# Per-slot drain semaphores replace the shared summed/copied counters between DVE, ACT and PE

A Trainium2 kernel in raw Bass, reviewed for correctness before it was run.

## The reference

~~~python
import numpy as np
import jax
import jax.numpy as jnp
def _softmax(x, axis=-1):
    return jax.nn.softmax(x, axis=axis)
def _gelu(x):
    return jax.nn.gelu(x, approximate=True)
def _silu(x):
    return jax.nn.silu(x)
def _sigmoid(x):
    return jax.nn.sigmoid(x)
def _layernorm(x, axis=-1, eps=1e-05):
    m = jnp.mean(x, axis=axis, keepdims=True)
    v = jnp.var(x, axis=axis, keepdims=True)
    return (x - m) / jnp.sqrt(v + eps)
def _scatter_add(tgt, idx, src, axis=0):
    return tgt.at[idx].add(src)
def _segment_sum(src, seg, n):
    return jax.ops.segment_sum(src, seg, n)
kernel_name = 'mk_cond_resid_d1_seqx_r2_f87d8e'
def setup_inputs(seed: int=0):
    np.random.seed(seed)
    _w = jnp.asarray
    def _rec_inputs():
        import jax
        import jax.numpy as jnp
        _rk = jax.random.key(seed)
        x = -7.109e-05 + 0.9999 * jax.random.normal(jax.random.fold_in(_rk, 1), (128, 128, 1024), jnp.float32)
        _lenS = 128 - jax.random.randint(jax.random.fold_in(_rk, 7), (128,), 0, max(1, 128 // 4) + 1, jnp.int32)
        _lenS2 = 128 - jax.random.randint(jax.random.fold_in(_rk, 8), (128,), 0, max(1, 128 // 4) + 1, jnp.int32)
        itok_B_0_7 = jax.random.randint(jax.random.fold_in(_rk, 11), (128,), 0, 8, jnp.int32)
        return (x, itok_B_0_7)
    x, itok_B_0_7 = _rec_inputs()
    def _L0_cond_setup():
        import jax, jax.numpy as jnp
        import numpy as np
        B, C, D, T, N_SUBJECTS = (128, 128, 128, 1024, 8)
        key = jax.random.key(seed)
        kx, ks, kw = jax.random.split(key, 3)
        x = jax.random.normal(kx, (B, C, T), dtype=jnp.float32)
        subjects = jax.random.randint(ks, (B,), 0, N_SUBJECTS, dtype=jnp.int64)
        weights = jax.random.normal(kw, (N_SUBJECTS, C, D), dtype=jnp.float32) * (1.0 / C ** 0.5)
        return {'x': x, 'subjects': subjects, 'weights': weights}
    _L0_cond_all = _L0_cond_setup()
    _L0_cond_in = {k: v for k, v in _L0_cond_all.items() if k in ('weights',)}
    del _L0_cond_all
    return {'x': x, 'itok_B_0_7': itok_B_0_7, 'L0_cond_weights': _L0_cond_in['weights']}
def reference(x, itok_B_0_7, L0_cond_weights):
    import jax
    import jax.numpy as jnp
    def _L0_cond_ref(x, subjects, weights):
        import jax, jax.numpy as jnp
        import numpy as np
        B, C, D, T, N_SUBJECTS = (128, 128, 128, 1024, 8)
        w = weights[subjects]
        out = jnp.einsum('bct,bcd->bdt', x, w)
        return out
    x = x + _L0_cond_ref(x, itok_B_0_7, L0_cond_weights)
    return x
_drawn_inputs = setup_inputs
def setup_inputs(seed=0):
    import zlib
    import numpy as np
    out = dict(_drawn_inputs(seed))
    spreads = {}
    factors = {}
    for name, (base, spread) in spreads.items():
        noise = np.random.default_rng([zlib.crc32(name.encode()), seed]).standard_normal(out[name].shape)
        drawn = base * np.exp(spread * noise) if base else spread * noise
        out[name] = jnp.asarray(drawn.astype(out[name].dtype))
    for name, factor in factors.items():
        out[name] = (out[name] * factor).astype(out[name].dtype)
    return out
~~~

## The kernel before

This version passed the check below.

~~~python
import numpy as np
import concourse.bass as bass
from concourse import mybir
from contextlib import ExitStack
PSUM_BANK_COLS = 512
DMA_INC = 16
SLOTS = 12
PAIR = 2
LOADS_AHEAD = 4
PICK_AHEAD = 4
PRODUCTS = 2
def subject_residual_kernel(nc, x, subjects, weights, out):
    f32, i32 = mybir.dt.float32, mybir.dt.int32
    B, C, T = x.shape
    S, _, D = weights.shape
    assert C == D == nc.NUM_PARTITIONS
    H, R = C // 2, 2
    TILES = B // 2
    LAPS, REST = divmod(TILES, SLOTS)
    assert LAPS and SLOTS % PRODUCTS == 0 and REST % PRODUCTS == 0 and REST == PICK_AHEAD > PRODUCTS
    PAIRS, PAIR_SLOTS = TILES // PAIR, SLOTS // PAIR
    assert SLOTS % PAIR == 0 and REST % PAIR == 0 and LOADS_AHEAD < PAIR_SLOTS
    BANKS = T // PSUM_BANK_COLS
    SINGLE = (*range(PAIR), *range(TILES - REST, TILES))
    SUBJECT_ROWS = 16
    def stores(pairs, place):
        return sum(PAIR if (pair * PAIR_SLOTS + place) * PAIR in SINGLE else 1 for pair in range(pairs))
    LOW, HIGH = slice(0, H), slice(H, C)
    EVEN, ODD = slice(0, H), slice(H, D)
    EVENS, ODDS = slice(0, S, 2), slice(1, S, 2)
    add = mybir.AluOpType.add
    x_of_pair = x.rearrange("(n j a) (h r) t -> n (a h) j (r t)", j=PAIR, a=2, r=R)
    out_of_pair = out.rearrange("(n j a) (h r) t -> n (a h) j (r t)", j=PAIR, a=2, r=R)
    with ExitStack() as ctx:
        x_ring = ctx.enter_context(nc.sbuf_tensor("x_ring", [C, SLOTS, R, T], f32))
        weight_halves = ctx.enter_context(nc.sbuf_tensor("weight_halves", [C, S // 2, R, D], f32))
        weight_bank = ctx.enter_context(nc.sbuf_tensor("weight_bank", [C, S, R, D], f32))
        weight_ring = ctx.enter_context(nc.sbuf_tensor("weight_ring", [C, SLOTS, R, D], f32))
        eye = ctx.enter_context(nc.sbuf_tensor("eye", [C, H], f32))
        subject_row = ctx.enter_context(nc.sbuf_tensor("subject_row", [SUBJECT_ROWS, B], i32))
        product = [[ctx.enter_context(nc.psum_tensor(f"product{i}_{a}", [D, T], f32)) for a in range(2)]
                   for i in range(PRODUCTS)]
        subjects_in = ctx.enter_context(nc.semaphore("subjects_in"))
        clamped = ctx.enter_context(nc.semaphore("clamped"))
        weights_in = ctx.enter_context(nc.semaphore("weights_in"))
        eye_zero = ctx.enter_context(nc.semaphore("eye_zero"))
        eye_low = ctx.enter_context(nc.semaphore("eye_low"))
        eye_high = ctx.enter_context(nc.semaphore("eye_high"))
        bank_low = ctx.enter_context(nc.semaphore("bank_low"))
        eyes_added = ctx.enter_context(nc.semaphore("eyes_added"))
        bank_high = ctx.enter_context(nc.semaphore("bank_high"))
        x_in = [ctx.enter_context(nc.semaphore(f"x_in{s}")) for s in range(PAIR_SLOTS)]
        x_out = [ctx.enter_context(nc.semaphore(f"x_out{s}")) for s in range(PAIR_SLOTS)]
        picked = ctx.enter_context(nc.semaphore("picked"))
        multiplied = ctx.enter_context(nc.semaphore("multiplied"))
        summed = ctx.enter_context(nc.semaphore("summed"))
        copied = ctx.enter_context(nc.semaphore("copied"))
        block = ctx.enter_context(nc.Block())
        @block.sync
        def _(sp):
            sp.dma_start(weight_halves[:, :, :, :],
                         weights.rearrange("(i a) (h r) d -> (a h) i (r d)", a=2, r=R)).then_inc(weights_in, DMA_INC)
            for pair in range(PAIRS):
                lap, place = divmod(pair, PAIR_SLOTS)
                if lap:
                    sp.wait_ge(x_out[place], stores(lap, place) * DMA_INC)
                elif place >= LOADS_AHEAD:
                    sp.wait_ge(x_in[place - LOADS_AHEAD], DMA_INC)
                sp.dma_start(x_ring[:, place * PAIR:(place + 1) * PAIR, :, :], x_of_pair[pair]).then_inc(x_in[place], DMA_INC)
        @block.gpsimd
        def _(pool):
            pool.memset(eye[:, :], 0.0).then_inc(eye_zero, 1)
            pool.wait_ge(eye_zero, 1)
            for begin, made in ((0, eye_low), (H, eye_high)):
                half = slice(begin, begin + H)
                pool.affine_select(eye[half, :], eye[half, :], pattern=[[-1, H]], base=0, channel_multiplier=1,
                                   compare_op=mybir.AluOpType.not_equal, fill=1.0).then_inc(made, 1)
        @block.vector
        def _(dve):
            def bank(half, source, subjects_of):
                return dve.tensor_copy(
                    weight_bank[half, subjects_of, :, :].rearrange("h i r (q k) -> h i r q k", q=2),
                    weight_halves[source, :, :, :].rearrange("h i r (k q) -> h i r q k", q=2))
            def add_eye(half, row, columns):
                cells = weight_bank[half, :, row, columns]
                return dve.tensor_tensor(cells, cells, eye[half, :].rearrange("h (s k) -> h s k", s=1).broadcast_to(
                    (H, S, H)), add)
            def subjects_of(tile):
                _, numbers = nc.values_load_multi_w_load_instructions(
                    subject_row[0:1, tile * 2:(tile + PICK_AHEAD) * 2], engines=(mybir.EngineType.DVE,), min_val=0,
                    max_val=S - 1, skip_runtime_bounds_check_because="DVE has clamped subject_row to 0 .. S - 1")
                return numbers
            def pick(slot, numbers):
                for subject, half in zip(numbers, (LOW, HIGH)):
                    done = dve.tensor_copy(weight_ring[half, slot, :, :], weight_bank[half, bass.ds(subject, 1), :, :])
                return done
            def sums(tile, slot):
                low, high = product[slot % PRODUCTS]
                dve.wait_ge(multiplied, tile + 1)
                dve.tensor_tensor(x_ring[LOW, slot, 0, :], low[LOW, :], x_ring[LOW, slot, 0, :], add)
                dve.tensor_tensor(x_ring[HIGH, slot, 1, :], high[HIGH, :], x_ring[HIGH, slot, 1, :], add).then_inc(summed, 1)
            dve.sem_inc(summed, PRODUCTS)
            dve.wait_ge(subjects_in, DMA_INC)
            dve.tensor_scalar(subject_row[0:1, :], subject_row[0:1, :], 0, S - 1, mybir.AluOpType.max,
                              mybir.AluOpType.min).then_inc(clamped, 1)
            dve.wait_ge(weights_in, DMA_INC)
            bank(LOW, LOW, EVENS)
            bank(LOW, HIGH, ODDS).then_inc(bank_low, 1)
            dve.wait_ge(eye_low, 1)
            dve.wait_ge(bank_low, 1)
            add_eye(LOW, 1, ODD)
            dve.wait_ge(eye_high, 1)
            dve.wait_ge(bank_high, 1)
            add_eye(HIGH, 0, EVEN).then_inc(eyes_added, 1)
            dve.wait_ge(eyes_added, 1)
            dve.wait_ge(clamped, 1)
            numbers = subjects_of(0)
            for tile in range(PICK_AHEAD):
                pick(tile, numbers[tile * 2:tile * 2 + 2]).then_inc(picked, 1)
            for tile in range(TILES):
                sums(tile, tile % SLOTS)
                ahead = tile + PICK_AHEAD
                if ahead < TILES:
                    if ahead % PICK_AHEAD == 0:
                        numbers = subjects_of(ahead)
                    own = ahead % PICK_AHEAD * 2
                    pick(ahead % SLOTS, numbers[own:own + 2])
        @block.scalar
        def _(act):
            def bank(half, source, subjects_of):
                return act.copy(
                    weight_bank[half, subjects_of, :, :].rearrange("h i r (q k) -> h i r q k", q=2),
                    weight_halves[source, :, :, :].rearrange("h i r (k q) -> h i r q k", q=2))
            def cross(tile, slot):
                low, high = product[slot % PRODUCTS]
                act.wait_ge(multiplied, tile + 1)
                act.copy(x_ring[LOW, slot, 1, :], low[HIGH, :])
                act.copy(x_ring[HIGH, slot, 0, :], high[LOW, :]).then_inc(copied, 1)
            def whole(tile):
                act.wait_ge(copied, tile + (PRODUCTS + 1))
                act.wait_ge(summed, tile + (PRODUCTS + 1))
            act.dma_start(subject_row[:, :], subjects.rearrange("(one b) -> one b", one=1).broadcast_to(
                (SUBJECT_ROWS, B))).then_inc(subjects_in, DMA_INC)
            act.sem_inc(copied, PRODUCTS)
            act.wait_ge(weights_in, DMA_INC)
            bank(HIGH, LOW, EVENS)
            bank(HIGH, HIGH, ODDS).then_inc(bank_high, 1)
            for tile in range(TILES):
                slot = tile % SLOTS
                place, j = divmod(slot, PAIR)
                cross(tile, slot)
                if tile in SINGLE:
                    whole(tile)
                    act.dma_start(out_of_pair[tile // PAIR, :, j, :], x_ring[:, slot, :, :]).then_inc(x_out[place], DMA_INC)
                elif j == PAIR - 1:
                    whole(tile)
                    act.dma_start(out_of_pair[tile // PAIR], x_ring[:, place * PAIR:(place + 1) * PAIR, :, :]).then_inc(
                        x_out[place], DMA_INC)
            for place in reversed(range(PAIR_SLOTS)):
                act.wait_ge(x_out[place], DMA_INC * stores(LAPS + (place < REST // PAIR), place))
        @block.tensor
        def _(pe):
            def multiply(tile, slot, landed):
                pe.wait_ge(summed, tile + 1)
                pe.wait_ge(copied, tile + 1)
                if slot % PAIR == 0:
                    pe.wait_ge(x_in[slot // PAIR], landed)
                for n in range(BANKS):
                    cols = slice(n * PSUM_BANK_COLS, (n + 1) * PSUM_BANK_COLS)
                    for r in range(R):
                        for a, half in enumerate((LOW, HIGH)):
                            last = pe.matmul(product[slot % PRODUCTS][a][:, cols], weight_ring[half, slot, r, :],
                                             x_ring[half, slot, r, cols], start=r == 0, stop=r == R - 1,
                                             tile_position=(a * H, 0))
                last.then_inc(multiplied, 1)
            pe.wait_ge(picked, PRODUCTS)
            with pe.Fori(0, LAPS) as lap:
                for slot in range(SLOTS):
                    multiply(lap * SLOTS + slot, slot, lap * DMA_INC + DMA_INC)
            for slot in range(REST):
                multiply(LAPS * SLOTS + slot, slot, DMA_INC * (LAPS + 1))
def kernel(x, itok_B_0_7, L0_cond_weights):
    import concourse.bacc as bacc
    from concourse.bass_utils import run_bass_kernel_spmd
    nc = bacc.Bacc("TRN2", target_bir_lowering=False, num_devices=1)
    arrays = {"x": np.ascontiguousarray(x), "subjects": np.ascontiguousarray(itok_B_0_7),
              "weights": np.ascontiguousarray(L0_cond_weights)}
    given = [nc.dram_tensor(name, a.shape, mybir.dt.from_np(a.dtype), kind="ExternalInput").ap()
             for name, a in arrays.items()]
    out = nc.dram_tensor("out", arrays["x"].shape, mybir.dt.float32, kind="ExternalOutput").ap()
    subject_residual_kernel(nc, *given, out)
    return run_bass_kernel_spmd(nc, [arrays], core_ids=[0]).results[0]["out"]
~~~

## The change

The change gives PE and the storing ACT queue a single semaphore per ring slot that says a tile's product has been fully taken out of PSUM. DVE collects ACT's half by waiting on `copied`, then raises `drained[slot]`, normally on the LOW weight pick that follows the sums. PE then needs one wait per tile instead of two, with a threshold that is just `lap + 1`, and ACT needs one wait before a store. Slots 10 and 11 start with one credit so that the first two multiplies may begin.

~~~diff
--- before.py
+++ after.py
@@ -52,10 +52,10 @@
         x_in = [ctx.enter_context(nc.semaphore(f"x_in{s}")) for s in range(PAIR_SLOTS)]
         x_out = [ctx.enter_context(nc.semaphore(f"x_out{s}")) for s in range(PAIR_SLOTS)]
         picked = ctx.enter_context(nc.semaphore("picked"))
         multiplied = ctx.enter_context(nc.semaphore("multiplied"))
-        summed = ctx.enter_context(nc.semaphore("summed"))
         copied = ctx.enter_context(nc.semaphore("copied"))
+        drained = [ctx.enter_context(nc.semaphore(f"drained{s}")) for s in range(SLOTS)]
         block = ctx.enter_context(nc.Block())
         @block.sync
         def _(sp):
             sp.dma_start(weight_halves[:, :, :, :],
@@ -89,18 +89,17 @@
                 _, numbers = nc.values_load_multi_w_load_instructions(
                     subject_row[0:1, tile * 2:(tile + PICK_AHEAD) * 2], engines=(mybir.EngineType.DVE,), min_val=0,
                     max_val=S - 1, skip_runtime_bounds_check_because="DVE has clamped subject_row to 0 .. S - 1")
                 return numbers
-            def pick(slot, numbers):
-                for subject, half in zip(numbers, (LOW, HIGH)):
-                    done = dve.tensor_copy(weight_ring[half, slot, :, :], weight_bank[half, bass.ds(subject, 1), :, :])
-                return done
+            def pick(half, slot, subject):
+                return dve.tensor_copy(weight_ring[half, slot, :, :], weight_bank[half, bass.ds(subject, 1), :, :])
             def sums(tile, slot):
                 low, high = product[slot % PRODUCTS]
                 dve.wait_ge(multiplied, tile + 1)
                 dve.tensor_tensor(x_ring[LOW, slot, 0, :], low[LOW, :], x_ring[LOW, slot, 0, :], add)
-                dve.tensor_tensor(x_ring[HIGH, slot, 1, :], high[HIGH, :], x_ring[HIGH, slot, 1, :], add).then_inc(summed, 1)
-            dve.sem_inc(summed, PRODUCTS)
+                dve.tensor_tensor(x_ring[HIGH, slot, 1, :], high[HIGH, :], x_ring[HIGH, slot, 1, :], add)
+            for slot in range(SLOTS - PRODUCTS, SLOTS):
+                dve.sem_inc(drained[slot], 1)
             dve.wait_ge(subjects_in, DMA_INC)
             dve.tensor_scalar(subject_row[0:1, :], subject_row[0:1, :], 0, S - 1, mybir.AluOpType.max,
                               mybir.AluOpType.min).then_inc(clamped, 1)
             dve.wait_ge(weights_in, DMA_INC)
@@ -115,17 +114,24 @@
             dve.wait_ge(eyes_added, 1)
             dve.wait_ge(clamped, 1)
             numbers = subjects_of(0)
             for tile in range(PICK_AHEAD):
-                pick(tile, numbers[tile * 2:tile * 2 + 2]).then_inc(picked, 1)
+                pick(LOW, tile, numbers[tile * 2])
+                pick(HIGH, tile, numbers[tile * 2 + 1]).then_inc(picked, 1)
             for tile in range(TILES):
-                sums(tile, tile % SLOTS)
+                slot = tile % SLOTS
+                sums(tile, slot)
                 ahead = tile + PICK_AHEAD
                 if ahead < TILES:
                     if ahead % PICK_AHEAD == 0:
                         numbers = subjects_of(ahead)
                     own = ahead % PICK_AHEAD * 2
-                    pick(ahead % SLOTS, numbers[own:own + 2])
+                    dve.wait_ge(copied, tile + 1)
+                    pick(LOW, ahead % SLOTS, numbers[own]).then_inc(drained[slot], 1)
+                    pick(HIGH, ahead % SLOTS, numbers[own + 1])
+                else:
+                    dve.wait_ge(copied, tile + 1)
+                    dve.sem_inc(drained[slot], 1)
         @block.scalar
         def _(act):
             def bank(half, source, subjects_of):
                 return act.copy(
@@ -136,13 +142,12 @@
                 act.wait_ge(multiplied, tile + 1)
                 act.copy(x_ring[LOW, slot, 1, :], low[HIGH, :])
                 act.copy(x_ring[HIGH, slot, 0, :], high[LOW, :]).then_inc(copied, 1)
             def whole(tile):
-                act.wait_ge(copied, tile + (PRODUCTS + 1))
-                act.wait_ge(summed, tile + (PRODUCTS + 1))
+                lap, slot = divmod(tile, SLOTS)
+                act.wait_ge(drained[slot], lap + (2 if slot >= SLOTS - PRODUCTS else 1))
             act.dma_start(subject_row[:, :], subjects.rearrange("(one b) -> one b", one=1).broadcast_to(
                 (SUBJECT_ROWS, B))).then_inc(subjects_in, DMA_INC)
-            act.sem_inc(copied, PRODUCTS)
             act.wait_ge(weights_in, DMA_INC)
             bank(HIGH, LOW, EVENS)
             bank(HIGH, HIGH, ODDS).then_inc(bank_high, 1)
             for tile in range(TILES):
@@ -159,11 +164,10 @@
             for place in reversed(range(PAIR_SLOTS)):
                 act.wait_ge(x_out[place], DMA_INC * stores(LAPS + (place < REST // PAIR), place))
         @block.tensor
         def _(pe):
-            def multiply(tile, slot, landed):
-                pe.wait_ge(summed, tile + 1)
-                pe.wait_ge(copied, tile + 1)
+            def multiply(slot, lap, landed):
+                pe.wait_ge(drained[slot - PRODUCTS], lap + 1)
                 if slot % PAIR == 0:
                     pe.wait_ge(x_in[slot // PAIR], landed)
                 for n in range(BANKS):
                     cols = slice(n * PSUM_BANK_COLS, (n + 1) * PSUM_BANK_COLS)
@@ -175,11 +179,11 @@
                 last.then_inc(multiplied, 1)
             pe.wait_ge(picked, PRODUCTS)
             with pe.Fori(0, LAPS) as lap:
                 for slot in range(SLOTS):
-                    multiply(lap * SLOTS + slot, slot, lap * DMA_INC + DMA_INC)
+                    multiply(slot, lap, lap * DMA_INC + DMA_INC)
             for slot in range(REST):
-                multiply(LAPS * SLOTS + slot, slot, DMA_INC * (LAPS + 1))
+                multiply(slot, LAPS, DMA_INC * (LAPS + 1))
 def kernel(x, itok_B_0_7, L0_cond_weights):
     import concourse.bacc as bacc
     from concourse.bass_utils import run_bass_kernel_spmd
     nc = bacc.Bacc("TRN2", target_bir_lowering=False, num_devices=1)
~~~

## The check

The check is the build for the chip, then a run in the instruction-level simulator with its race detector on. The run must end, and the outputs must be finite and agree with the reference within bounds. The ways it can end:

A. it passes
B. a data race: two accesses to the same memory (SBUF, PSUM or DRAM) that nothing orders, a PSUM bank conflict among them
C. a semaphore race: a wait that different increments can meet, or an increment or clear that is not ordered with a wait and can change what the wait sees
D. deadlock or hang: instructions wait on each other for ever, whether the build finds the cycle, the simulator stops, or the run times out
E. NaN or inf turns up in an output or on the way
F. wrong values: finite, but they differ from the reference by more than the check allows
G. a read of memory that was never written or still holds another tile's data, or an access out of bounds
H. the build refuses the kernel: no space, an operand or instruction that the hardware rules do not allow, or a check of the builder such as low-precision accumulation
I. the chip stops the program with an error

## The review, before the run

Sizes: TILES = 64, LAPS = 5, REST = 4, PAIR_SLOTS = 6. PSUM holds four [128, 1024] fp32 products, which is all eight banks. `SINGLE` is tiles 0, 1 and 60 to 63.

**Counts on `drained`.**
- PE waits `drained[slot - PRODUCTS]` for `lap + 1`. Slots 0 and 1 index -2 and -1, which are slots 10 and 11.
- Those two get one credit from `dve.sem_inc(drained[slot], 1)` before the loop. At lap 0 the credit meets the wait. At lap 5, `drained[10]` needs 6 and has 1 + 5.
- Slot 2 at lap 5 needs `drained[0]` >= 6, from tiles 0, 12, 24, 36, 48 and 60.
- `whole` asks for `lap + 2` on slots 10 and 11 and `lap + 1` elsewhere. These match.

**Counts on `copied`.** The initial credit is gone, and DVE waits `tile + 1` for the tile's own cross copies. No reader with the old offset remains, and no use of `summed` is left.

**Deadlock.** ACT's `cross(tile)` needs only `multiplied`. DVE's iteration needs `multiplied` and that cross. `whole(tile)` needs DVE's iteration of the same tile. PE needs tile - 2. There is no cycle.

**Weight ring.** `pick` for tile + 4 overwrites the slot of tile - 8, already multiplied. Through tile 61, PE's wait follows an engine-carried increment later than both halves of that tile's pick. Tiles 0 and 1 are covered by `picked`.

**Products and x_ring, tiles 0 to 59.** `pick(LOW, ahead % SLOTS, numbers[own]).then_inc(drained[slot], 1)` is an engine instruction behind both sums in DVE's FIFO. Its completion therefore covers the sums, the same reliance the earlier version had in `bank` and `sums`. ACT's copies are covered through `dve.wait_ge(copied, tile + 1)`. DVE and ACT read different partition halves of each product bank.

**Products and x_ring, tiles 60 to 63.** This is the place to trust least. With no pick left, the code runs:

`dve.wait_ge(copied, tile + 1)`
`dve.sem_inc(drained[slot], 1)`

The second tensor_tensor in `sums` has lost its `.then_inc(summed, 1)`, so nothing reports when the last sums finish. The Trainium skill's PSUM page says that sequencer instructions wait only for earlier instructions to be dispatched, so an increment on one is no completion signal. Its VectorE page lists a semaphore op among the instructions the sequencer handles alone. The `copied` wait proves only that ACT has finished.

The timing is close. By the VectorE page's cycle table, two 1024-column fp32 adds from PSUM take about 2 × (120 + 1024)/0.96 ≈ 2.4 µs. ACT's two copies take about 2 × (172 + 1024)/1.2 ≈ 2.0 µs, so `copied` can arrive while the second add still runs.

Three pairs are then unordered:
- ACT's store of tile 60 reads `x_ring[:, 0, :, :]` while DVE may still write `x_ring[HIGH, 0, 1, :]`. Tiles 61 to 63 are alike.
- PE's multiply of tiles 62 and 63 writes `product[0]` and `product[1]` while DVE may still read `high[HIGH, :]` of tiles 60 and 61.
- `pick(HIGH, ...)` for tile 63 follows the last engine-carried increment, so PE's read of that weight half rests only on the bare increment of tile 61.

The pre-loop `sem_inc` calls are harmless, because no earlier work depends on them. The forecast turns on whether the race detector separates a sequencer increment from engine completion. The kernel's own same-engine waits on `clamped`, `bank_low` and `eyes_added` suggest that issue order alone is not enough.

**Other points found safe.**
- About 36 semaphores are used.
- `lap + 1` is a simpler register expression than the old one.
- Increments to one `drained` semaphore from the engine and the sequencer are twelve tiles apart and ordered through `multiplied`.
- Shapes, dtypes, matmul flags and numerics are unchanged.

Chances: A 0.27, B 0.62, C 0.03, D 0.02, E 0.01, F 0.03, G 0.01, H 0.01, I 0.00.

Forecast: B

## The result

The version failed with a data race.

~~~text
RaceCondition: Single-core race (core 0)
READ(x_ring) without proper synchronization with prior op WRITE(x_ring) which is DVE instruction #254, but this READ is only synchronized with DVE instructions through #252. The current op is SDMA packets on HWDGE queue of Activation (qActDynamicHW) engines 0,1,2,3,4,5,6,7,8,9,10,11,12,13,14,15 (#32 on engine 0).
Prior Instruction I-1677 : DVE TensorTensor wait:S[multiplied]>=61 out=[dt.float32@x_ring_set:[[24576, 64], [1, 1024]]] in=[dt.float32@product0_0_set:[[1024, 64], [1, 1024]], dt.float32@x_ring_set:[[24576, 64], [1, 1024]]] op=AluOpType.add 
Current Instruction I-1948 : ACT DMACopy wait:S[drained0]>=6 out=[dt.float32@out_set+15728640:[[2048, 128], [1, 2048]]] in=[dt.float32@x_ring_set:[[24576, 128], [1, 2048]]] queue=qActDynamicHW mode=Copy oob_is_err=True cce_op=AluOpType.bypass single_packet=False ant_dge_precooked=True  update:S[x_out0]+=16
~~~

## The repair

A later version passed the same check. Against the failing version:

~~~diff
--- before.py
+++ after.py
@@ -92,11 +92,12 @@
                 return numbers
             def pick(half, slot, subject):
                 return dve.tensor_copy(weight_ring[half, slot, :, :], weight_bank[half, bass.ds(subject, 1), :, :])
-            def sums(tile, slot):
-                low, high = product[slot % PRODUCTS]
+            def sum_low(tile, slot):
                 dve.wait_ge(multiplied, tile + 1)
-                dve.tensor_tensor(x_ring[LOW, slot, 0, :], low[LOW, :], x_ring[LOW, slot, 0, :], add)
-                dve.tensor_tensor(x_ring[HIGH, slot, 1, :], high[HIGH, :], x_ring[HIGH, slot, 1, :], add)
+                dve.tensor_tensor(x_ring[LOW, slot, 0, :], product[slot % PRODUCTS][0][LOW, :], x_ring[LOW, slot, 0, :], add)
+            def sum_high(slot):
+                return dve.tensor_tensor(x_ring[HIGH, slot, 1, :], product[slot % PRODUCTS][1][HIGH, :],
+                                         x_ring[HIGH, slot, 1, :], add)
             for slot in range(SLOTS - PRODUCTS, SLOTS):
                 dve.sem_inc(drained[slot], 1)
             dve.wait_ge(subjects_in, DMA_INC)
@@ -119,9 +120,10 @@
                 pick(HIGH, tile, numbers[tile * 2 + 1]).then_inc(picked, 1)
             for tile in range(TILES):
                 slot = tile % SLOTS
-                sums(tile, slot)
+                sum_low(tile, slot)
                 ahead = tile + PICK_AHEAD
                 if ahead < TILES:
+                    sum_high(slot)
                     if ahead % PICK_AHEAD == 0:
                         numbers = subjects_of(ahead)
                     own = ahead % PICK_AHEAD * 2
@@ -130,7 +132,7 @@
                     pick(HIGH, ahead % SLOTS, numbers[own + 1])
                 else:
                     dve.wait_ge(copied, tile + 1)
-                    dve.sem_inc(drained[slot], 1)
+                    sum_high(slot).then_inc(drained[slot], 1)
         @block.scalar
         def _(act):
             def bank(half, source, subjects_of):
~~~

## Which parts matter

Each of these was run through the same check:

- the repair without its part at lines 133 to 133 (from `dve.sem_inc(drained[slot], 1)`) of the failing version: failed with a data race, as before

## Why

For tiles 60 to 63 the only increment of the tile's `drained[slot]` is on an instruction that does not report the sums as finished. `ahead = tile + PICK_AHEAD` reaches 64 at tile 60, so those four trips take the branch

`dve.wait_ge(copied, tile + 1)`
`dve.sem_inc(drained[slot], 1)`

The second tensor_tensor in `sums` also no longer carries an increment. The earlier version had `.then_inc(summed, 1)` there on every tile. In trips 0 to 59 the increment sits on `pick(LOW, ...)`, an engine instruction behind both sums in DVE's queue. In the last four trips nothing that completes behind the sums carries one.

**Reading the message.** The store writes at `out_set+15728640`. One batch of `out` has 128 × 1024 = 131072 elements, and 15728640 / 131072 = 120, which is the first batch of tile 60. It waits `S[drained0]>=6`, which agrees with `whole(60)`: lap 5, slot 0, threshold 6. The prior write waits `S[multiplied]>=61`, has 64 partitions and reads `product0_0`, so it is the LOW sum of tile 60.

**The instruction numbers.** Count DVE's data instructions from 1. Before the loop there are 1 clamp, 2 `bank` copies, 2 `add_eye` and 8 picks, 13 in all. Trips 0 to 59 have two sums and two picks each, 240 in all, so they end at #253. The LOW sum of tile 60 is then #254, as printed.

By the same count #252 is `pick(LOW, ...)` of trip 59, which makes the sixth increment of `drained[11]`. ACT waited for exactly that in `whole(59)`, whose threshold is 4 + 2. So ACT's knowledge of DVE stops at #252, and meeting `drained0 >= 6` through the bare increment added nothing. The store of tile 60 reads all 128 partitions of the slot, including what #254 writes.

**The repair.** The line that removes the fault is

`sum_high(slot).then_inc(drained[slot], 1)`

The increment now fires when the HIGH sum completes. The LOW sum is ahead of it in DVE's FIFO, and `dve.wait_ge(copied, tile + 1)` stands before it, so one increment covers both sums and ACT's copies.

The HIGH sum has to move behind that wait, or its increment would not vouch for ACT's half. That is why `sums` is split into `sum_low` and `sum_high`. The split and the `sum_high(slot)` call in the `if` branch only make this possible; trips 0 to 59 issue the same instructions in the same order as before.

The run of parts agrees. With line 133 left as `dve.sem_inc(drained[slot], 1)` the race came back. In that variant the last four trips issue no HIGH sum at all, so the unordered LOW sum and the bare increment are enough for the race.

This is a cure, because the signal now follows the completion of the work that it reports. The two `dve.sem_inc` credits before the loop are unchanged in the repaired version, which passed; they report no earlier work.

**Not settled.** Only one pair was printed. By the code, the store of tile 60 against its HIGH sum and the stores of tiles 61 to 63 against their sums lacked order in the same way, and two other kinds of pair lacked it as well: PE's multiplies of tiles 62 and 63 against DVE's reads of the products of tiles 60 and 61, and PE's read of tile 63's HIGH weights. No printed message shows any of these; the repaired increments order them all.

## On a chip

Possibly harmful, though no chip run is shown: the Trainium skill's PSUM page says that a sequencer instruction waits only for earlier ones to be dispatched, so the increment can fire with a sum still in flight. The store could then send out stale residual rows, and by the code PE could write a product bank that DVE is still reading, which that page describes as a collision error with wrong data. Whether the timing lets it happen depends on ACT's copies ending before DVE's sums and on the DMA's start-up delay, which was not measured.

## The review in hindsight

The review was right, and the deciding step was to leave trips 0 to 59 and ask what carries the increment once no pick is left: "The second tensor_tensor in `sums` has lost its `.then_inc(summed, 1)`, so nothing reports when the last sums finish." Its first listed pair, "ACT's store of tile 60", is the access that the tool stopped on.

One detail was narrower than the fact. The review had DVE still writing `x_ring[HIGH, 0, 1, :]`, because its timing estimate left only the second add running. The checker reported the LOW sum. Its message goes by which DVE instructions a wait covers, and the last engine-carried increment was on the pick of trip 59, ahead of both sums. The code already showed that, so the estimate of 2.4 µs against 2.0 µs was not needed for the forecast.

## What to carry to other kernels

When a change merges or moves the completion signals of an engine's compute, list for every trip, the last ones included, which instruction carries the increment, and check that it is an engine instruction of that engine at or behind the compute it vouches for, or that a wait for that compute or an explicit drain stands before it. A branch that has no engine instruction left to carry the signal must not fall back on a bare semaphore increment with neither a wait for the work's own completion nor an explicit drain before it; such an increment follows dispatch and not completion. If one signal must also cover another engine's work, put the wait on that engine before the carrying instruction, as the repair does with its last sum.
